# A change to a kernel

A Trainium2 kernel in raw Bass. Each change is traced through the code before it is run; then its result is given, and at the end why.

## The inputs

From the reference program:

~~~python
kernel_name = 'mk_gnn_resnorm_d1_gnn_r8_658456'
_drawn_inputs = setup_inputs
def setup_inputs(seed: int=0):
    np.random.seed(seed)
    _w = jnp.asarray
    def _rec_inputs():
        import jax
        import jax.numpy as jnp
        _gk = jax.random.key(seed)
        x = -0.0005121 + 1.001 * jax.random.normal(jax.random.fold_in(_gk, 1), (12500, 64), jnp.float32)
        src = jax.random.randint(jax.random.fold_in(_gk, 2), (400000,), 0, 12500, jnp.int32)
        dst = jnp.minimum((12500 * jax.random.uniform(jax.random.fold_in(_gk, 3), (400000,)) ** 2.0).astype(jnp.int32), 99999)
        _o = jnp.argsort(dst, stable=True)
        src = src[_o]
        dst = dst[_o]
        edge_attr_64 = -9.77346e-05 + 0.999888 * jax.random.normal(jax.random.fold_in(_gk, 12), (400000, 64), jnp.float32)
        return (x, src, dst, edge_attr_64)
    x, src, dst, edge_attr_64 = _rec_inputs()
    def _L0_gnn_setup():
        import jax, jax.numpy as jnp
        import numpy as np
        N_NODES = 6250
        N_EDGES = 100000
        NDIM_IN = 64
        EDIM = 64
        NDIM_OUT = 64
        key = jax.random.key(seed)
        ks = jax.random.split(key, 8)
        def xav(k, shape):
            fan_in, fan_out = (shape[0], shape[-1])
            std = np.sqrt(2.0) * np.sqrt(2.0 / (fan_in + fan_out))
            return jax.random.normal(k, shape, dtype=jnp.float32) * std
        return {'nfeats': jax.random.normal(ks[0], (N_NODES, NDIM_IN), dtype=jnp.float32), 'efeats': jax.random.normal(ks[1], (N_EDGES, EDIM), dtype=jnp.float32), 'W_ne': xav(ks[2], (NDIM_IN + EDIM, NDIM_OUT)), 'W_attn': xav(ks[3], (2 * NDIM_IN + EDIM, 1)), 'b_attn': jnp.zeros((1,), dtype=jnp.float32), 'W_out': xav(ks[4], (NDIM_IN + NDIM_OUT, NDIM_OUT)), 'src': jax.random.randint(ks[5], (N_EDGES,), 0, N_NODES, dtype=jnp.int64 if jax.config.jax_enable_x64 else jnp.int32), 'dst': jax.random.randint(ks[6], (N_EDGES,), 0, N_NODES, dtype=jnp.int64 if jax.config.jax_enable_x64 else jnp.int32)}
    _L0_gnn_all = _L0_gnn_setup()
    _L0_gnn_in = {k: v for k, v in _L0_gnn_all.items() if k in ('W_ne', 'W_attn', 'b_attn', 'W_out')}
    del _L0_gnn_all
    return {'x': x, 'src': src, 'dst': dst, 'edge_attr_64': edge_attr_64, 'L0_gnn_W_ne': _L0_gnn_in['W_ne'], 'L0_gnn_W_attn': _L0_gnn_in['W_attn'], 'L0_gnn_b_attn': _L0_gnn_in['b_attn'], 'L0_gnn_W_out': _L0_gnn_in['W_out']}
def setup_inputs(seed=0):
    import zlib
    import numpy as np
    out = dict(_drawn_inputs(seed))
    spreads = {}
    factors = {}
    for name, (base, spread) in spreads.items():
        noise = np.random.default_rng([zlib.crc32(name.encode()), seed]).standard_normal(out[name].shape)
        drawn = base * np.exp(spread * noise) if base else spread * noise
        out[name] = jnp.asarray(drawn.astype(out[name].dtype))
    for name, factor in factors.items():
        out[name] = (out[name] * factor).astype(out[name].dtype)
    return out
~~~

## The kernel

This version passes the check below. Parts that the changes do not touch are left out, as marked.

~~~python
from contextlib import ExitStack
import concourse.bass as bass
from concourse import mybir
F32 = mybir.dt.float32
I32 = mybir.dt.int32
U32 = mybir.dt.uint32
ALU = mybir.AluOpType
ACT = mybir.ActivationFunctionType
AX = mybir.AxisListType.X
AXY = mybir.AxisListType.XY
P = 128
J = 8
ST = P * J
RING = 10
LAG = 3
BEHIND = 2
AHEAD = 3
F = 64
XW = F + 1
EF_AT = 528
ONE_PAST = EF_AT + 8 * F
SLOT = 1056
AW = 2 * XW
SLOPE = 0.01
EPS = 1e-5
FAR = 2.0 ** 48
UNSEEN = 1e24
KEEP = 1e30
TINY = 1e-30
CB = 14
def graph_attention(nc, x, src, dst, ef, w_ne, w_att, b_att, w_out, out):
    N, E = x.shape[0], src.shape[0]
    NB = -(-N // P)
    NL = N - (NB - 1) * P
    NT = -(-E // ST)
    PL = (E - (NT - 1) * ST) // J
    TURNS = (NT - 1) // RING
    PAIRS = NB // 2
    YT = YS = 7
    TC = -(-NT // P)
    OCT = NB // 8
    NR = NB - 8 * OCT
# ... lines 43 to 47 left out
    with ctx:
        def sb(name, shape, dt=F32):
            return ctx.enter_context(nc.sbuf_tensor(name, shape, dt))
        def ps(name, shape, dt=F32):
            return ctx.enter_context(nc.psum_tensor(name, shape, dt))
        def sem(name):
            return ctx.enter_context(nc.semaphore(name))
        bounds_i = nc.dram_tensor("bounds_i", (TC * P, 2), I32, kind="Internal").ap()
        bounds_f = nc.dram_tensor("bounds_f", (TC * P, 2), F32, kind="Internal").ap()
        scores = nc.dram_tensor("scores", (2, ST), F32, kind="Internal").ap()
        ident = sb("ident", [P, P])
# ... lines 59 to 63 left out
        ba = sb("ba", [P, 1])
# ... lines 65 to 74 left out
        acc = sb("acc", [P, (NB + 1) * AW])
        accv = acc[:, :].rearrange("p (b f) -> p b f", f=AW)
        accz = acc[:, :].rearrange("p (b k w) -> p b k w", k=2, w=XW)
        node = sb("node", [P, NB + 1, 3])
        V = sb("V", [P, RING * SLOT + (J - 1) * XW + 2 * (EF_AT - J + 1) - SLOT])
        Vs = V[:, 0:RING * SLOT].rearrange("p (s w) -> p s w", w=SLOT)
        Vx = Vs[:, :, 0:J * XW].rearrange("p s (j w) -> p s j w", w=XW)
# ... lines 82 to 89 left out
        half = sb("half", [P, NT, 2])
# ... lines 91 to 96 left out
        u = sb("u", [P, 2, J])
        um = sb("um", [P, ST])
        e1 = sb("e1", [P, ST])
        zb = sb("zb", [P, ST])
        zT = dbc[:, :, :].bitcast(F32)
        pT = sb("pT", [P, 2, 512])
        nbias = sb("nbias", [P, 1])
        wnode = sb("wnode", [P, 3])
        slopes = sb("slopes", [P, 3])
        bounds = sb("bounds", [P, 3])
        cmax = sb("cmax", [P, 1])
        nn = sb("nn", [P, 1])
        ebias = sb("ebias", [P, 3])
        alpha = sb("alpha", [P, LAG + 1, 2])
        rl = sb("rl", [P, NB])
        mean = sb("mean", [P, 8])
        var = sb("var", [P, NB])
        rstd = sb("rstd", [P, NB])
        raw = acc[:, :].bitcast(I32)
        dst_t = raw[:, 0:TC * ST].rearrange("p (c e) -> p c e", c=TC)
        psE = ps("psE", [P, ST])
        psS = ps("psS", [P, ST])
        psT = ps("psT", [P, 2, 512])
        psG = ps("psG", [P, 512])
        psM = ps("psM", [P, 512])
        wa_v = psM[:, 0:2 * F].rearrange("p (k f) -> p k f", f=F)
# ... lines 123 to 129 left out
        u_in = [sem(f"u_in{r}") for r in range(2)]
# ... lines 131 to 136 left out
        lowf_in = sem("lowf_in")
# ... lines 138 to 152 left out
        y_ready = sem("y_ready")
        y_copied = sem("y_copied")
        v_free = [sem(f"v_free{s}") for s in range(RING)]
        sq_done = sem("sq_done")
        e_done = sem("e_done")
        mx_done = sem("mx_done")
        tr = [sem("tr0"), sem("tr1")]
        pt = [sem("pt0"), sem("pt1")]
        agg_half = sem("agg_half")
        agg_done = sem("agg_done")
        pt_clear = sem("pt_clear")
        merged = sem("merged")
        node_set = sem("node_set")
        wn0 = sem("wn0")
        wn1 = sem("wn1")
        prod_done = sem("prod_done")
        cmax_done = sem("cmax_done")
        nbias_done = sem("nbias_done")
        bounds_done = sem("bounds_done")
        nn_done = sem("nn_done")
        ebias_done = sem("ebias_done")
        scaled = sem("scaled")
        u_done = sem("u_done")
        all_merged = sem("all_merged")
# ... lines 177 to 180 left out
        o_read = sem("o_read")
# ... lines 182 to 190 left out
        def width(o):
            return 8 if not isinstance(o, int) or 0 <= o < OCT else NR if o == OCT else 0
        def octets(engine, octet, late):
            for o in range(4):
                octet(o, o % 2)
            with engine.Fori(2, OCT // 2) if OCT > 4 else ExitStack() as i:
                if OCT > 4:
                    octet(2 * i, 0)
                    octet(2 * i + 1, 1)
            for o in range(max(4, OCT), OCT + 1 + late):
                octet(o, o % 2)
        block = ctx.enter_context(nc.Block())
        def edge_rows(dram, t):
            return dram[bass.ds(t * ST, ST)] if not isinstance(t, int) else dram[t * ST:(t + 1) * ST]
# ... lines 205 to 207 left out
            def load_src(t, s):
                sp.dma_start(srcs[:, s, :], edge_rows(src, t).rearrange("(p j) -> p j", j=J).bitcast(U32)).then_inc(idx_in[s], 16)
            def load_ef(t, s):
                sp.dma_start(Ve[:, s, :, :], (ef[bass.ds(t * ST, ST), :]).rearrange("(p j) f -> p j f", j=J)).then_inc(ef_in[s], 16)
            def load_dst(t, r):
                sp.dma_start(dbc[:, r, :], edge_rows(dst, t).rearrange("(a e) -> a e", a=1).broadcast_to((P, ST))).then_inc(d_in[r], 16)
            def store_scores(n, r):
                sp.wait_ge(u_done, n + 1)
                sp.dma_start(scores[r, :].rearrange("(p j) -> p j", j=J), u[:, r, :]).then_inc(u_out, 16)
            def spread_scores(n, r):
                sp.wait_ge(u_out, 16 * n + 16)
                sp.dma_start(ubc[:, r, :], scores[r:r + 1, :].broadcast_to((P, ST))).then_inc(u_in[r], 16)
# ... lines 220 to 251 left out
            def step(k, s):
                t, n, r = RING * k + s, RING * k + (s - RING + LAG + 2), (s + LAG) % 2
                store_scores(n, r)
                load_dst(n, r)
                spread_scores(n, r)
                if not isinstance(k, int) or s + AHEAD < RING:
                    ahead = (s + AHEAD) % RING
                    sp.wait_ge(h_in[ahead], 16 * J * (k + (1 if s + AHEAD >= RING else 0)))
                    load_src(t + AHEAD, ahead)
                sp.wait_ge(v_free[s], k + (1 if s >= RING - BEHIND else 0))
                load_ef(t, s)
# ... lines 263 to 298 left out
        def _(pool):
# ... lines 300 to 308 left out
            def gather(s, n):
                for j in range(J):
                    nc.gpsimd.indirect_dma_start(Vx[0:n, s, j, 0:F], None, x[:, :],
                                                 bass.IndirectOffsetOnAxis(ap=srcs[0:n, s, j:j + 1], axis=0)).then_inc(h_in[s], 16)
# ... lines 313 to 331 left out
            def octet(o, par):
                w = width(o)
                pool.wait_ge(z_turned, 2 * o + 2)
                nc.gpsimd.tensor_tensor((e1, zb)[par][:, 0:w * P].rearrange("p (b k f) -> p b k f", k=2, f=F), accz[:, bass.ds(8 * o, w), :, 0:F],
                                        rl[:, bass.ds(8 * o, w)].unsqueeze(2).unsqueeze(3).broadcast_to((P, w, 2, F)), ALU.mult).then_inc(z_ready, 1)
            octets(pool, octet, 0)
        @block.scalar
        def _(act):
# ... lines 340 to 365 left out
            def y_pair(n):
                act.wait_ge(y_ready, n + 2)
                nc.scalar.copy(xsT[:, :], xT_y)
                nc.scalar.copy(y1[:, bass.ds(2 * n, 2), :].rearrange("p b f -> p (b f)"), y_out).then_inc(y_copied, 1)
            def x_pair(n):
                nc.scalar.copy(xs[:, :], xt[:, bass.ds(2 * n, 2), :].rearrange("p b f -> p (b f)")).then_inc(xs_ready, 1)
# ... lines 372 to 376 left out
            block_of = [act.alloc_register(f"b_{i}_before_act") for i in range(LAG + 1)]
            slots = [act.alloc_register(f"alpha_slot{i}_act") for i in range(LAG + 1)]
            spare = act.alloc_register("alpha_slot_spare_act")
            act.reg_mov(g, 1)
            for i in range(LAG + 1):
                act.reg_mov(slots[i], i)
                act.reg_mov(block_of[i], 0)
            def weights_out(G, i):
                act.wait_ge(tr[i], G + i)
                act.wait_ge((agg_half, agg_done)[i], G + i)
                nc.scalar.copy(pT[:, i, :], psT[:, i, :]).then_inc(pt[i], 1)
            def rescale(G):
                bb = act.snap(block_of[LAG - 1], min_val=0, max_val=NB - 1)
                sl = act.snap(slots[LAG - 1], min_val=0, max_val=LAG)
                act.wait_ge(lowf_in, 16)
                act.wait_ge(merged, G + 1)
                for i in range(2):
                    row = accv[:, bass.ds(bb + i, 1), :].rearrange("p a f -> p (a f)")
                    last = nc.scalar.mul(row, row, alpha[:, bass.ds(sl, 1), i])
                last.then_inc(scaled, 1)
            def pass_on():
                act.reg_mov(spare, act.snap(slots[LAG]))
                for i in range(LAG, 0, -1):
                    act.reg_mov(block_of[i], act.snap(block_of[i - 1]))
                    act.reg_mov(slots[i], act.snap(slots[i - 1]))
                act.reg_mov(slots[0], act.snap(spare))
                act.reg_add(g, g, 1)
            def supertile(k, s, ahead):
                t = RING * k + s
                act.reg_mov(low_block, act.snap(coming[0]))
                act.reg_mov(count, act.snap(coming[1]))
                first = act.snap(low_block, min_val=0, max_val=NB - 1)
                windows = act.snap(count, min_val=1, max_val=NB)
                if ahead:
                    act.wait_ge(d_in[s % 2], 16 * (RING // 2 * k + s // 2) + 16)
                else:
                    act.wait_ge(d_in[s % 2], 16 * (t // 2) + 32)
                with act.Fori(0, windows) as w:
                    G = act.snap(g)
                    act.reg_mov(block_of[0], first + w)
                    act.wait_ge(lowf_in, 16)
                    nc.scalar.activation(nbias[:, :], nidbias[:, bass.ds(t, 1)], ACT.Identity, bias=wshift[:, bass.ds(w, 1)]).then_inc(nbias_done, 1)
                    act.wait_ge(nbias_done, G)
                    nc.scalar.activation(psS[:, :], dbc[:, s % 2, :], ACT.Square, bias=nbias[:, 0:1], scale=FAR).then_inc(sq_done, 1)
                    rescale(G)
                    act.wait_ge(nn_done, G)
                    nc.scalar.activation(ebias[:, :], wnode[:, :], ACT.Identity, bias=nn[:, 0:1], scale=-1.0).then_inc(ebias_done, 1)
                    act.wait_ge(lowf_in, 16)
                    act.wait_ge(ebias_done, G)
                    nc.scalar.activation(alpha[:, bass.ds(act.snap(slots[0], min_val=0, max_val=LAG), 1), :].rearrange("p a k -> p (a k)"),
                                         half[:, bass.ds(t, 1), :].rearrange("p a k -> p (a k)"), ACT.Exp, scale=ebias[:, 2:3])
                    nc.scalar.activation(psE[:, :], um[:, :], ACT.Exp, bias=ebias[:, 1:2], scale=SLOPE)
                    nc.scalar.activation(zb[:, :], um[:, :], ACT.Exp, bias=ebias[:, 0:1]).then_inc(e_done, 1)
                    weights_out(G, 0)
                    weights_out(G, 1)
                    pass_on()
                if ahead:
                    act.load(coming, trip[0:1, bass.ds(2 * t + 2, 2)])
# ... lines 435 to 456 left out
            def octet(o, par):
                w, w1, w3 = width(o), width(o - 1), width(o - 3)
                if w3:
                    blk3 = bass.ds(8 * (o - 3), w3)
                    act.wait_ge(var_done, o - 2)
                    nc.scalar.activation(rstd[:, blk3], var[:, blk3], ACT.Sqrt).then_inc(std_ready, 1)
                for i in range(-(-w // 4)):
                    m = min(4, w - 4 * i)
                    act.wait_ge(z_turned, 2 * o + i + 5)
                    if i == 0:
                        act.wait_ge(o_ready, o + 1)
                    nc.scalar.copy(zT[:, par, 512 * i:512 * i + m * P], psT[:, i, 0:m * P]).then_inc(z_copied, 1)
                if w1:
                    act.wait_ge(cen_done, o)
                    nc.scalar.activation(ubc[:, 1 - par, 0:w1 * F].rearrange("p (b f) -> p b f", f=F), y0[:, bass.ds(8 * (o - 1), w1), :],
                                         ACT.Square).then_inc(sq_ready, 1)
            octets(act, octet, 3)
        @block.vector
        def _(dve):
            steps = [0]
            def step(ins):
                steps[0] += 1
                ins.then_inc(dve_step, 1)
                dve.wait_ge(dve_step, steps[0])
# ... lines 481 to 484 left out
            nc.vector.memset(Vs[:, :, ONE_PAST:ONE_PAST + 1], 0.0)
            nc.vector.memset(node[:, :, 2:3], UNSEEN)
            nc.vector.memset(node[:, NB:NB + 1, 0:2], 0.0)
            nc.vector.memset(alpha[:, :, :], 1.0)
            nc.vector.memset(slopes[:, 0:1], -1.0)
            nc.vector.memset(slopes[:, 1:2], -SLOPE)
            nc.vector.memset(slopes[:, 2:3], 0.0)
# ... lines 492 to 495 left out
            def dot(b, n, w, dest):
                step(nc.vector.tensor_tensor(prod[:, 0:n * F].rearrange("p (b f) -> p b f", f=F), xt[:, b:b + n, 0:F],
                                             wa[:, w * F:(w + 1) * F].unsqueeze(1).broadcast_to((P, n, F)), ALU.mult))
                return nc.vector.tensor_reduce(dest, prod[:, 0:n * F].rearrange("p (b f) -> p b f", f=F), AX, ALU.add)
# ... lines 500 to 519 left out
                if b + n == NB:
                    dve.wait_ge(xr_in, 16)
                step(dot(b, n, 1, node[:, b:b + n, 0]))
            step(nc.vector.tensor_scalar(node[:, 0:NB, 0], node[:, 0:NB, 0], ba[:, 0:1], -1.0, ALU.add, ALU.mult))
            step(nc.vector.tensor_scalar(node[:, 0:NB, 1], node[:, 0:NB, 0], SLOPE, None, ALU.mult))
            def edge_product(s):
                for k, rows in enumerate((Vx[:, s, :, 0:F], Ve[:, s, :, :])):
                    last = nc.vector.tensor_tensor(prod[:, k * J * F:(k + 1) * J * F].rearrange("p (j f) -> p j f", f=F), rows,
                                                   wa_v[:, k:k + 1, :].broadcast_to((P, J, F)), ALU.mult)
                return last
            def edge_score(i):
                return nc.vector.tensor_reduce(u[:, i, :], prod[:, :].rearrange("p (k j f) -> p j k f", k=2, f=F), AXY, ALU.add)
# ... lines 532 to 548 left out
            step(nc.vector.tensor_scalar(keep[:, :, :], half[:, :, :], -KEEP, KEEP, ALU.mult, ALU.add))
            dve.wait_ge(wz_copied, 1)
            nc.vector.memset(psG[:, :], 0.0).then_inc(agg_done, 1)
            nc.vector.memset(pT[:, :, :], 0.0).then_inc(pt_clear, 1)
            nc.vector.memset(psE[:, :], 0.0)
            step(nc.vector.memset(zb[:, :], 0.0))
            nc.vector.memset(psT[:, 1, :], 0.0).then_inc(tr[1], 1)
            dve.sem_inc(e_done, 1)
            dve.sem_inc(scaled, 1)
            dve.sem_inc(merged, 1)
            dve.wait_ge(acc_cleared, 2)
            dve.sem_inc(node_set, 1)
            dve.wait_ge(trip_in, 16)
# ... lines 562 to 573 left out
            def merge(G):
                tb = dve.snap(tile_of[LAG], min_val=0, max_val=NT - 1)
                bb = dve.snap(block_of[LAG], min_val=0, max_val=NB - 1)
                dve.wait_ge(scaled, G)
                dve.wait_ge(agg_done, G)
                for i in range(2):
                    row = accv[:, bass.ds(bb + i, 1), :].rearrange("p a f -> p (a f)")
                    last = nc.vector.scalar_tensor_tensor(row, psG[:, 0:AW], half[:, bass.ds(tb, 1), i], row, ALU.mult, ALU.add)
                last.then_inc(merged, 1)
            def weigh(G):
                dve.wait_ge(e_done, G)
                dve.wait_ge(tr[1], G)
                nc.vector.tensor_tensor(e1[:, :], zb[:, :], psE[:, :], ALU.max).then_inc(mx_done, 1)
            def pass_on():
                for i in range(LAG, 0, -1):
                    dve.reg_mov(tile_of[i], dve.snap(tile_of[i - 1]))
                    dve.reg_mov(block_of[i], dve.snap(block_of[i - 1]))
                dve.reg_add(g, g, 1)
            def supertile(k, s, left, y_steps=None):
                t = RING * k + s
                s2, k2 = (s + 2) % RING, k + (s + 2) // RING
                r = s % 2
                dve.reg_mov(low_block, dve.snap(coming[0]))
                dve.reg_mov(count, dve.snap(coming[1]))
                first = dve.snap(low_block, min_val=0, max_val=NB - 1)
                windows = dve.snap(count, min_val=1, max_val=NB)
                dve.reg_mov(tile_of[0], t)
                scored = 16 * (RING // 2 * k + s // 2) + 16
                with dve.Fori(0, windows) as w:
                    G = dve.snap(g)
                    dve.reg_mov(bn, first + w)
                    b = dve.snap(bn, min_val=0, max_val=NB - 1)
                    dve.reg_mov(block_of[0], b)
                    ts = bass.ds(t, 1)
                    dve.wait_ge(node_set, G)
                    dve.wait_ge(u_in[r], scored)
                    dve.wait_ge(e_done, G)
                    nc.vector.tensor_scalar(wnode[:, :], node[:, bass.ds(b, 1), :].rearrange("p a k -> p (a k)"), half[:, ts, 0], None, ALU.mult).then_inc(wn0, 1)
                    weigh(G)
                    dve.wait_ge(wn0, G)
                    nc.vector.scalar_tensor_tensor(wnode[:, :], node[:, bass.ds(b + 1, 1), :].rearrange("p a k -> p (a k)"), half[:, ts, 1], wnode[:, :],
                                                   ALU.mult, ALU.add).then_inc(wn1, 1)
                    merge(G)
                    dve.wait_ge(lowf_in, 16)
                    dve.wait_ge(mx_done, G)
                    dve.wait_ge(sq_done, G)
                    nc.vector.tensor_tensor_reduce(out=um[:, :], in0=ubc[:, r, :], in1=psS[:, :], scale=1.0, scalar=-3e38,
                                                   op0=ALU.subtract, op1=ALU.max, accum_out=cmax[:, :]).then_inc(cmax_done, 1)
                    dve.wait_ge(cmax_done, G)
                    dve.wait_ge(wn1, G)
                    nc.vector.scalar_tensor_tensor(bounds[:, :], slopes[:, :], cmax[:, 0:1], wnode[:, :], ALU.mult, ALU.add).then_inc(bounds_done, 1)
                    dve.wait_ge(bounds_done, G)
                    nc.vector.tensor_reduce(nn[:, :], bounds[:, :], AX, ALU.min).then_inc(nn_done, 1)
                    dve.wait_ge(nn_done, G)
                    nc.vector.scalar_tensor_tensor(node[:, bass.ds(b, 2), 2], keep[:, ts, :].rearrange("p a k -> p (a k)"), nn[:, 0:1], node[:, bass.ds(b, 2), 2],
                                                   ALU.add, ALU.min).then_inc(node_set, 1)
                    pass_on()
                if left >= 1:
                    dve.load(coming, trip[0:1, bass.ds(2 * t + 2, 2)])
                if left >= 2:
                    dve.wait_ge(ef_in[s2], 16 * k2 + 16)
                    dve.wait_ge(h_in[s2], 16 * J * k2 + 16 * J)
                    if y_steps is not None:
                        dve.wait_ge(y_ready, y_steps + 1)
                    edge_product(s2).then_inc(prod_done, 1)
                    dve.wait_ge(u_out, 16 * t + 16)
                    dve.wait_ge(prod_done, t + 1)
                    edge_score(r).then_inc(u_done, 1)
                    dve.wait_ge(u_done, t + 3)
            with dve.Fori(0, YT) as k:
                for s in range(RING):
                    supertile(k, s, RING, YS * k + min(s, YS))
            dve.wait_ge(y_ready, PAIRS + 2)
            with dve.Fori(YT, TURNS - 1) as k:
                for s in range(RING):
                    supertile(k, s, RING)
            for s in range(RING):
                supertile(TURNS - 1, s, RING - s)
            supertile(TURNS, 0, 0)
            for i in range(LAG):
                if i == 0:
                    weigh(dve.snap(g))
                merge(dve.snap(g))
                pass_on()
            dve.wait_ge(merged, dve.snap(g))
            step(nc.vector.tensor_scalar(rl[:, :], accv[:, 0:NB, F], TINY, None, ALU.max))
            nc.vector.reciprocal(rl[:, :], rl[:, :]).then_inc(all_merged, 1)
            dve.sem_inc(o_read, 2)
            dve.wait_ge(y_copied, PAIRS + 2)
            def octet(o, par):
                w, w1, w2 = width(o), width(o - 1), width(o - 2)
                if w:
                    rows = y0[:, bass.ds(8 * o, w), :]
                    prodv = prod[:, 0:w * F].rearrange("p (b f) -> p b f", f=F)
                    dve.wait_ge(o_ready, o + 3)
                    nc.vector.tensor_tensor(rows, rows, psE[:, par * 512:par * 512 + w * F].rearrange("p (b f) -> p b f", f=F), ALU.add).then_inc(o_read, 1)
                if w1:
                    blk1 = bass.ds(8 * (o - 1), w1)
                    dve.wait_ge(sq_ready, o)
                    nc.vector.tensor_reduce(var[:, blk1], ubc[:, 1 - par, 0:w1 * F].rearrange("p (b f) -> p b f", f=F), AX, ALU.add).then_inc(sq_summed, 1)
                if w:
                    dve.wait_ge(o_read, o + 3)
                    nc.vector.scalar_tensor_tensor(prodv, rows, 0.0, xt[:, bass.ds(8 * o, w), 0:F], ALU.max, ALU.add).then_inc(relu_done, 1)
                if w1:
                    dve.wait_ge(sq_summed, o)
                    nc.vector.tensor_scalar(var[:, blk1], var[:, blk1], 1.0 / F, EPS, ALU.mult, ALU.add).then_inc(var_done, 1)
                if w:
                    dve.wait_ge(relu_done, o + 1)
                    nc.vector.tensor_reduce(mean[:, 0:w], prodv, AX, ALU.add).then_inc(sum_done, 1)
                if w2:
                    blk2 = bass.ds(8 * (o - 2), w2)
                    dve.wait_ge(std_ready, o - 1)
                    nc.vector.reciprocal(rstd[:, blk2], rstd[:, blk2]).then_inc(rstd_done, 1)
                if w:
                    dve.wait_ge(sum_done, o + 1)
                    nc.vector.scalar_tensor_tensor(rows, mean[:, 0:w].unsqueeze(2).broadcast_to((P, w, F)), -1.0 / F, prodv, ALU.mult, ALU.add).then_inc(cen_done, 1)
                if w2:
                    dve.wait_ge(rstd_done, o - 1)
                    nc.vector.tensor_tensor(y0[:, blk2, :], y0[:, blk2, :], rstd[:, blk2].unsqueeze(2).broadcast_to((P, w2, F)), ALU.mult).then_inc(rows_ready, 1)
            octets(dve, octet, 2)
        @block.tensor
        def _(pe):
# ... lines 696 to 700 left out
            def y_turn():
                nc.tensor.transpose(xT_y, xs[:, :], ident[:, :])
            def y_multiply():
                return nc.tensor.matmul(y_out, xsT[:, :], wo_xx[:, :], start=True, stop=True)
            def y_pair(n):
                pe.wait_ge(xs_ready, n + 1)
                pe.wait_ge(y_copied, n + 1)
                y_turn()
                y_multiply().then_inc(y_ready, 1)
            g = pe.alloc_register("g_pe")
            coming = pe.alloc_register("coming_pe")
            count = pe.alloc_register("count_pe")
            slot = [pe.alloc_register(f"slot_{i}_before") for i in range(LAG)]
            for i in range(LAG):
                pe.reg_mov(slot[i], 0)
            pe.reg_mov(g, 1)
            pe.wait_ge(pt_clear, 1)
            pe.sem_inc(pt[0], 1)
            pe.sem_inc(pt[1], 1)
            pe.sem_inc(y_ready, 1)
            def turn(i):
                for j in range(4):
                    last = nc.tensor.transpose(psT[:, i, j * P:(j + 1) * P], e1[:, :].rearrange("q (p j) -> q j p", j=J)[:, 4 * i + j, :], ident[:, :])
                last.then_inc(tr[i], 1)
            def multiply(i, sv):
                for j in range(4):
                    last = nc.tensor.matmul(psG[:, 0:AW], pT[:, i, j * P:(j + 1) * P],
                                            V[:, bass.ds(sv + XW * (4 * i + j), 2 * (EF_AT - 4 * i - j))].rearrange("p (k w) -> p k w", k=2)[:, :, 0:XW],
                                            start=(i == 0 and j == 0), stop=(i == 1 and j == 3))
                last.then_inc((agg_half, agg_done)[i], 1)
            def window(turns):
                G = pe.snap(g)
                sv = pe.snap(slot[2], min_val=0, max_val=(RING - 1) * SLOT)
                pe.wait_ge(pt[0], G)
                pe.wait_ge(pt[1], G)
                if turns:
                    pe.wait_ge(mx_done, G)
                    turn(0)
                    turn(1)
                pe.wait_ge(merged, G + 1)
                multiply(0, sv)
                multiply(1, sv)
            def pass_on():
                for i in range(LAG - 1, 0, -1):
                    pe.reg_mov(slot[i], pe.snap(slot[i - 1]))
                pe.reg_add(g, g, 1)
            def supertile(t, s, ahead):
                pe.reg_mov(count, pe.snap(coming))
                windows = pe.snap(count, min_val=1, max_val=NB)
                pe.reg_mov(slot[0], s * SLOT)
                with pe.Fori(0, windows):
                    window(True)
                    pass_on()
                if ahead:
                    pe.load(coming, trip[0:1, bass.ds(2 * t + 3, 1)])
                    pe.wait_ge(agg_done, pe.snap(g))
                    pe.sem_inc(v_free[(s - BEHIND) % RING], 1)
            pe.wait_ge(trip_in, 16)
            pe.load(coming, trip[0:1, 1:2])
            with pe.Fori(0, YT) as k:
# ... lines 761 to 769 left out
                for s in range(RING):
                    supertile(RING * k + s, s, True)
            supertile(NT - 1, 0, False)
            window(True)
            pass_on()
            window(False)
            pe.sem_inc(z_turned, 4)
            pe.sem_inc(o_ready, 2)
            def octet(o, par):
                w, w1 = width(o), width(o - 1)
                if w:
                    pe.wait_ge(z_ready, o + 1)
                for i in range(-(-w // 4)):
                    pe.wait_ge(z_copied, 2 * o + i + 1)
                    m = min(4, w - 4 * i)
                    for j in range(m):
                        last = nc.tensor.transpose(psT[:, i, j * P:(j + 1) * P], (e1, zb)[par][:, (4 * i + j) * P:(4 * i + j + 1) * P], ident[:, :])
                    last.then_inc(z_turned, 1)
                if w1:
                    pe.wait_ge(o_read, o)
                    for i in range(-(-w1 // 4)):
                        pe.wait_ge(z_copied, 2 * o + i + 1)
                        for j in range(4 * i, min(w1, 4 * i + 4)):
                            last = nc.tensor.matmul(psE[:, (1 - par) * 512 + j * F:(1 - par) * 512 + (j + 1) * F], zT[:, 1 - par, j * P:(j + 1) * P],
                                                    wz[:, :], start=True, stop=True)
                    last.then_inc(o_ready, 1)
            octets(pe, octet, 1)
_INS = ['x', 'src', 'dst', 'edge_attr_64', 'L0_gnn_W_ne', 'L0_gnn_W_attn', 'L0_gnn_b_attn', 'L0_gnn_W_out']
_OUTS = [((12500, 64), 'float32')]
def kernel(**inputs):
# ... lines 800 to 805 left out
    for name in _INS:
        a = _np.ascontiguousarray(inputs[name])
        arrays[f"in_{name}_dram"] = a
        args.append(nc.dram_tensor(f"in_{name}_dram", a.shape, _mybir.dt.from_np(a.dtype), kind="ExternalInput").ap())
    for i, (shape, dtype) in enumerate(_OUTS):
        dt = _mybir.dt.from_np(_np.dtype(dtype))
        args.append(nc.dram_tensor(f"out_{i}_dram", shape, dt, kind="ExternalOutput").ap())
# ... lines 813 to 816 left out
~~~

## The check

Each version is built for the chip and then run in the instruction-level simulator with its race detector on. The run must end, and the outputs must be finite and agree with the reference within bounds. A version can fail by a data race, a semaphore race, a deadlock, NaN or inf, wrong values, a read of memory that it has not written, or a refusal by the build. The simulator fills memory that was never written with NaN and refuses most reads of bytes that still belong to an earlier tile.

## Change 1, to the kernel above

~~~diff
--- before.py
+++ after.py
@@ -13,7 +13,7 @@
 ST = P * J
 RING = 10
 LAG = 3
-BEHIND = 2
+BEHIND = 3
 AHEAD = 3
 F = 64
 XW = F + 1
@@ -75,7 +75,7 @@
         acc = sb("acc", [P, (NB + 1) * AW])
         accv = acc[:, :].rearrange("p (b f) -> p b f", f=AW)
         accz = acc[:, :].rearrange("p (b k w) -> p b k w", k=2, w=XW)
-        node = sb("node", [P, NB + 1, 3])
+        node = sb("node", [P, NB + 1, 5])
         V = sb("V", [P, RING * SLOT + (J - 1) * XW + 2 * (EF_AT - J + 1) - SLOT])
         Vs = V[:, 0:RING * SLOT].rearrange("p (s w) -> p s w", w=SLOT)
         Vx = Vs[:, :, 0:J * XW].rearrange("p s (j w) -> p s j w", w=XW)
@@ -97,16 +97,15 @@
         u = sb("u", [P, 2, J])
         um = sb("um", [P, ST])
         e1 = sb("e1", [P, ST])
-        zb = sb("zb", [P, ST])
         zT = dbc[:, :, :].bitcast(F32)
         pT = sb("pT", [P, 2, 512])
         nbias = sb("nbias", [P, 1])
-        wnode = sb("wnode", [P, 3])
+        wnode = sb("wnode", [P, 5])
         slopes = sb("slopes", [P, 3])
         bounds = sb("bounds", [P, 3])
         cmax = sb("cmax", [P, 1])
         nn = sb("nn", [P, 1])
-        ebias = sb("ebias", [P, 3])
+        dif = sb("dif", [P, 1])
         alpha = sb("alpha", [P, LAG + 1, 2])
         rl = sb("rl", [P, NB])
         mean = sb("mean", [P, 8])
@@ -114,9 +113,8 @@
         rstd = sb("rstd", [P, NB])
         raw = acc[:, :].bitcast(I32)
         dst_t = raw[:, 0:TC * ST].rearrange("p (c e) -> p c e", c=TC)
-        psE = ps("psE", [P, ST])
         psS = ps("psS", [P, ST])
-        psT = ps("psT", [P, 2, 512])
+        psT = ps("psT", [P, 4, 512])
         psG = ps("psG", [P, 512])
         psM = ps("psM", [P, 512])
         wa_v = psM[:, 0:2 * F].rearrange("p (k f) -> p k f", f=F)
@@ -155,12 +153,12 @@
         v_free = [sem(f"v_free{s}") for s in range(RING)]
         sq_done = sem("sq_done")
         e_done = sem("e_done")
-        mx_done = sem("mx_done")
+        low_done = sem("low_done")
+        lr_done = sem("lr_done")
         tr = [sem("tr0"), sem("tr1")]
         pt = [sem("pt0"), sem("pt1")]
         agg_half = sem("agg_half")
         agg_done = sem("agg_done")
-        pt_clear = sem("pt_clear")
         merged = sem("merged")
         node_set = sem("node_set")
         wn0 = sem("wn0")
@@ -170,7 +168,7 @@
         nbias_done = sem("nbias_done")
         bounds_done = sem("bounds_done")
         nn_done = sem("nn_done")
-        ebias_done = sem("ebias_done")
+        dif_done = sem("dif_done")
         scaled = sem("scaled")
         u_done = sem("u_done")
         all_merged = sem("all_merged")
@@ -332,7 +330,7 @@
             def octet(o, par):
                 w = width(o)
                 pool.wait_ge(z_turned, 2 * o + 2)
-                nc.gpsimd.tensor_tensor((e1, zb)[par][:, 0:w * P].rearrange("p (b k f) -> p b k f", k=2, f=F), accz[:, bass.ds(8 * o, w), :, 0:F],
+                nc.gpsimd.tensor_tensor((e1, um)[par][:, 0:w * P].rearrange("p (b k f) -> p b k f", k=2, f=F), accz[:, bass.ds(8 * o, w), :, 0:F],
                                         rl[:, bass.ds(8 * o, w)].unsqueeze(2).unsqueeze(3).broadcast_to((P, w, 2, F)), ALU.mult).then_inc(z_ready, 1)
             octets(pool, octet, 0)
         @block.scalar
@@ -377,19 +375,23 @@
             block_of = [act.alloc_register(f"b_{i}_before_act") for i in range(LAG + 1)]
             slots = [act.alloc_register(f"alpha_slot{i}_act") for i in range(LAG + 1)]
             spare = act.alloc_register("alpha_slot_spare_act")
+            banks = [act.alloc_register("banks_act"), act.alloc_register("banks_before_act")]
+            act.reg_mov(banks[0], 0)
+            act.reg_mov(banks[1], 2)
             act.reg_mov(g, 1)
             for i in range(LAG + 1):
                 act.reg_mov(slots[i], i)
                 act.reg_mov(block_of[i], 0)
             def weights_out(G, i):
-                act.wait_ge(tr[i], G + i)
-                act.wait_ge((agg_half, agg_done)[i], G + i)
-                nc.scalar.copy(pT[:, i, :], psT[:, i, :]).then_inc(pt[i], 1)
+                turned = act.snap(banks[1], min_val=0, max_val=2)
+                act.wait_ge(tr[i], G)
+                act.wait_ge((agg_half, agg_done)[i], G + 1)
+                nc.scalar.copy(pT[:, i, :], psT[:, bass.ds(turned + i, 1), :].rearrange("p a e -> p (a e)")).then_inc(pt[i], 1)
             def rescale(G):
                 bb = act.snap(block_of[LAG - 1], min_val=0, max_val=NB - 1)
                 sl = act.snap(slots[LAG - 1], min_val=0, max_val=LAG)
                 act.wait_ge(lowf_in, 16)
-                act.wait_ge(merged, G + 1)
+                act.wait_ge(merged, G)
                 for i in range(2):
                     row = accv[:, bass.ds(bb + i, 1), :].rearrange("p a f -> p (a f)")
                     last = nc.scalar.mul(row, row, alpha[:, bass.ds(sl, 1), i])
@@ -400,11 +402,13 @@
                     act.reg_mov(block_of[i], act.snap(block_of[i - 1]))
                     act.reg_mov(slots[i], act.snap(slots[i - 1]))
                 act.reg_mov(slots[0], act.snap(spare))
+                act.reg_mov(banks[1], act.snap(banks[0]))
                 act.reg_add(g, g, 1)
             def supertile(k, s, ahead):
                 t = RING * k + s
                 act.reg_mov(low_block, act.snap(coming[0]))
                 act.reg_mov(count, act.snap(coming[1]))
+                act.reg_mov(banks[0], 2 * (s % 2))
                 first = act.snap(low_block, min_val=0, max_val=NB - 1)
                 windows = act.snap(count, min_val=1, max_val=NB)
                 if ahead:
@@ -418,15 +422,20 @@
                     nc.scalar.activation(nbias[:, :], nidbias[:, bass.ds(t, 1)], ACT.Identity, bias=wshift[:, bass.ds(w, 1)]).then_inc(nbias_done, 1)
                     act.wait_ge(nbias_done, G)
                     nc.scalar.activation(psS[:, :], dbc[:, s % 2, :], ACT.Square, bias=nbias[:, 0:1], scale=FAR).then_inc(sq_done, 1)
+                    act.wait_ge(wn1, G)
+                    act.wait_ge(cmax_done, G)
+                    nc.scalar.activation(psS[:, :], um[:, :], ACT.Identity, bias=wnode[:, 4:5], scale=SLOPE).then_inc(low_done, 1)
+                    act.wait_ge(nn_done, G)
+                    nc.scalar.activation(dif[:, :], wnode[:, 2:3], ACT.Identity, bias=nn[:, 0:1], scale=-1.0).then_inc(dif_done, 1)
+                    act.wait_ge(lowf_in, 16)
+                    act.wait_ge(dif_done, G)
+                    nc.scalar.activation(alpha[:, bass.ds(act.snap(slots[0], min_val=0, max_val=LAG), 1), :].rearrange("p a k -> p (a k)"),
+                                         half[:, bass.ds(t, 1), :].rearrange("p a k -> p (a k)"), ACT.Exp, scale=dif[:, 0:1])
                     rescale(G)
-                    act.wait_ge(nn_done, G)
-                    nc.scalar.activation(ebias[:, :], wnode[:, :], ACT.Identity, bias=nn[:, 0:1], scale=-1.0).then_inc(ebias_done, 1)
-                    act.wait_ge(lowf_in, 16)
-                    act.wait_ge(ebias_done, G)
-                    nc.scalar.activation(alpha[:, bass.ds(act.snap(slots[0], min_val=0, max_val=LAG), 1), :].rearrange("p a k -> p (a k)"),
-                                         half[:, bass.ds(t, 1), :].rearrange("p a k -> p (a k)"), ACT.Exp, scale=ebias[:, 2:3])
-                    nc.scalar.activation(psE[:, :], um[:, :], ACT.Exp, bias=ebias[:, 1:2], scale=SLOPE)
-                    nc.scalar.activation(zb[:, :], um[:, :], ACT.Exp, bias=ebias[:, 0:1]).then_inc(e_done, 1)
+                    act.wait_ge(tr[0], G)
+                    act.wait_ge(tr[1], G)
+                    act.wait_ge(lr_done, G)
+                    nc.scalar.activation(e1[:, :], um[:, :], ACT.Exp, bias=nn[:, 0:1]).then_inc(e_done, 1)
                     weights_out(G, 0)
                     weights_out(G, 1)
                     pass_on()
@@ -485,6 +494,7 @@
             nc.vector.memset(Vs[:, :, ONE_PAST:ONE_PAST + 1], 0.0)
             nc.vector.memset(node[:, :, 2:3], UNSEEN)
             nc.vector.memset(node[:, NB:NB + 1, 0:2], 0.0)
+            nc.vector.memset(node[:, NB:NB + 1, 3:5], 0.0)
             nc.vector.memset(alpha[:, :, :], 1.0)
             nc.vector.memset(slopes[:, 0:1], -1.0)
             nc.vector.memset(slopes[:, 1:2], -SLOPE)
@@ -520,8 +530,10 @@
                 if b + n == NB:
                     dve.wait_ge(xr_in, 16)
                 step(dot(b, n, 1, node[:, b:b + n, 0]))
-            step(nc.vector.tensor_scalar(node[:, 0:NB, 0], node[:, 0:NB, 0], ba[:, 0:1], -1.0, ALU.add, ALU.mult))
+            step(nc.vector.tensor_scalar(node[:, 0:NB, 3], node[:, 0:NB, 0], ba[:, 0:1], None, ALU.add))
+            step(nc.vector.tensor_scalar(node[:, 0:NB, 0], node[:, 0:NB, 3], -1.0, None, ALU.mult))
             step(nc.vector.tensor_scalar(node[:, 0:NB, 1], node[:, 0:NB, 0], SLOPE, None, ALU.mult))
+            step(nc.vector.tensor_scalar(node[:, 0:NB, 4], node[:, 0:NB, 3], SLOPE, None, ALU.mult))
             def edge_product(s):
                 for k, rows in enumerate((Vx[:, s, :, 0:F], Ve[:, s, :, :])):
                     last = nc.vector.tensor_tensor(prod[:, k * J * F:(k + 1) * J * F].rearrange("p (j f) -> p j f", f=F), rows,
@@ -549,13 +561,13 @@
             step(nc.vector.tensor_scalar(keep[:, :, :], half[:, :, :], -KEEP, KEEP, ALU.mult, ALU.add))
             dve.wait_ge(wz_copied, 1)
             nc.vector.memset(psG[:, :], 0.0).then_inc(agg_done, 1)
-            nc.vector.memset(pT[:, :, :], 0.0).then_inc(pt_clear, 1)
-            nc.vector.memset(psE[:, :], 0.0)
-            step(nc.vector.memset(zb[:, :], 0.0))
-            nc.vector.memset(psT[:, 1, :], 0.0).then_inc(tr[1], 1)
+            for i in range(2):
+                nc.vector.memset(psT[:, i:4:2, :], 0.0).then_inc(tr[i], 1)
+            dve.wait_ge(agg_done, 1)
+            dve.sem_inc(agg_done, 1)
+            dve.sem_inc(agg_half, 2)
             dve.sem_inc(e_done, 1)
             dve.sem_inc(scaled, 1)
-            dve.sem_inc(merged, 1)
             dve.wait_ge(acc_cleared, 2)
             dve.sem_inc(node_set, 1)
             dve.wait_ge(trip_in, 16)
@@ -580,10 +592,6 @@
                     row = accv[:, bass.ds(bb + i, 1), :].rearrange("p a f -> p (a f)")
                     last = nc.vector.scalar_tensor_tensor(row, psG[:, 0:AW], half[:, bass.ds(tb, 1), i], row, ALU.mult, ALU.add)
                 last.then_inc(merged, 1)
-            def weigh(G):
-                dve.wait_ge(e_done, G)
-                dve.wait_ge(tr[1], G)
-                nc.vector.tensor_tensor(e1[:, :], zb[:, :], psE[:, :], ALU.max).then_inc(mx_done, 1)
             def pass_on():
                 for i in range(LAG, 0, -1):
                     dve.reg_mov(tile_of[i], dve.snap(tile_of[i - 1]))
@@ -597,36 +605,41 @@
                 dve.reg_mov(count, dve.snap(coming[1]))
                 first = dve.snap(low_block, min_val=0, max_val=NB - 1)
                 windows = dve.snap(count, min_val=1, max_val=NB)
+                if left >= 1:
+                    dve.wait_ge(agg_done, dve.snap(g))
+                    dve.sem_inc(v_free[(s - BEHIND) % RING], 1)
                 dve.reg_mov(tile_of[0], t)
                 scored = 16 * (RING // 2 * k + s // 2) + 16
+                if not isinstance(k, int):
+                    scored = dve.snap(scored)
                 with dve.Fori(0, windows) as w:
                     G = dve.snap(g)
                     dve.reg_mov(bn, first + w)
                     b = dve.snap(bn, min_val=0, max_val=NB - 1)
                     dve.reg_mov(block_of[0], b)
                     ts = bass.ds(t, 1)
+                    merge(G)
                     dve.wait_ge(node_set, G)
-                    dve.wait_ge(u_in[r], scored)
                     dve.wait_ge(e_done, G)
                     nc.vector.tensor_scalar(wnode[:, :], node[:, bass.ds(b, 1), :].rearrange("p a k -> p (a k)"), half[:, ts, 0], None, ALU.mult).then_inc(wn0, 1)
-                    weigh(G)
                     dve.wait_ge(wn0, G)
                     nc.vector.scalar_tensor_tensor(wnode[:, :], node[:, bass.ds(b + 1, 1), :].rearrange("p a k -> p (a k)"), half[:, ts, 1], wnode[:, :],
                                                    ALU.mult, ALU.add).then_inc(wn1, 1)
-                    merge(G)
                     dve.wait_ge(lowf_in, 16)
-                    dve.wait_ge(mx_done, G)
+                    dve.wait_ge(u_in[r], scored)
                     dve.wait_ge(sq_done, G)
                     nc.vector.tensor_tensor_reduce(out=um[:, :], in0=ubc[:, r, :], in1=psS[:, :], scale=1.0, scalar=-3e38,
                                                    op0=ALU.subtract, op1=ALU.max, accum_out=cmax[:, :]).then_inc(cmax_done, 1)
                     dve.wait_ge(cmax_done, G)
                     dve.wait_ge(wn1, G)
-                    nc.vector.scalar_tensor_tensor(bounds[:, :], slopes[:, :], cmax[:, 0:1], wnode[:, :], ALU.mult, ALU.add).then_inc(bounds_done, 1)
+                    nc.vector.scalar_tensor_tensor(bounds[:, :], slopes[:, :], cmax[:, 0:1], wnode[:, 0:3], ALU.mult, ALU.add).then_inc(bounds_done, 1)
                     dve.wait_ge(bounds_done, G)
                     nc.vector.tensor_reduce(nn[:, :], bounds[:, :], AX, ALU.min).then_inc(nn_done, 1)
                     dve.wait_ge(nn_done, G)
                     nc.vector.scalar_tensor_tensor(node[:, bass.ds(b, 2), 2], keep[:, ts, :].rearrange("p a k -> p (a k)"), nn[:, 0:1], node[:, bass.ds(b, 2), 2],
                                                    ALU.add, ALU.min).then_inc(node_set, 1)
+                    dve.wait_ge(low_done, G)
+                    nc.vector.scalar_tensor_tensor(um[:, :], um[:, :], wnode[:, 3:4], psS[:, :], ALU.add, ALU.max).then_inc(lr_done, 1)
                     pass_on()
                 if left >= 1:
                     dve.load(coming, trip[0:1, bass.ds(2 * t + 2, 2)])
@@ -651,11 +664,9 @@
                 supertile(TURNS - 1, s, RING - s)
             supertile(TURNS, 0, 0)
             for i in range(LAG):
-                if i == 0:
-                    weigh(dve.snap(g))
                 merge(dve.snap(g))
                 pass_on()
-            dve.wait_ge(merged, dve.snap(g))
+            dve.wait_ge(merged, dve.snap(g) - 1)
             step(nc.vector.tensor_scalar(rl[:, :], accv[:, 0:NB, F], TINY, None, ALU.max))
             nc.vector.reciprocal(rl[:, :], rl[:, :]).then_inc(all_merged, 1)
             dve.sem_inc(o_read, 2)
@@ -666,7 +677,7 @@
                     rows = y0[:, bass.ds(8 * o, w), :]
                     prodv = prod[:, 0:w * F].rearrange("p (b f) -> p b f", f=F)
                     dve.wait_ge(o_ready, o + 3)
-                    nc.vector.tensor_tensor(rows, rows, psE[:, par * 512:par * 512 + w * F].rearrange("p (b f) -> p b f", f=F), ALU.add).then_inc(o_read, 1)
+                    nc.vector.tensor_tensor(rows, rows, psS[:, par * 512:par * 512 + w * F].rearrange("p (b f) -> p b f", f=F), ALU.add).then_inc(o_read, 1)
                 if w1:
                     blk1 = bass.ds(8 * (o - 1), w1)
                     dve.wait_ge(sq_ready, o)
@@ -710,17 +721,18 @@
             g = pe.alloc_register("g_pe")
             coming = pe.alloc_register("coming_pe")
             count = pe.alloc_register("count_pe")
-            slot = [pe.alloc_register(f"slot_{i}_before") for i in range(LAG)]
-            for i in range(LAG):
+            slot = [pe.alloc_register(f"slot_{i}_before") for i in range(2)]
+            for i in range(2):
                 pe.reg_mov(slot[i], 0)
             pe.reg_mov(g, 1)
-            pe.wait_ge(pt_clear, 1)
+            room = pe.alloc_register("room_pe")
             pe.sem_inc(pt[0], 1)
             pe.sem_inc(pt[1], 1)
             pe.sem_inc(y_ready, 1)
-            def turn(i):
+            def turn(i, r):
                 for j in range(4):
-                    last = nc.tensor.transpose(psT[:, i, j * P:(j + 1) * P], e1[:, :].rearrange("q (p j) -> q j p", j=J)[:, 4 * i + j, :], ident[:, :])
+                    last = nc.tensor.transpose(psT[:, 2 * r + i, j * P:(j + 1) * P],
+                                               e1[:, :].rearrange("q (p j) -> q j p", j=J)[:, 4 * i + j, :], ident[:, :])
                 last.then_inc(tr[i], 1)
             def multiply(i, sv):
                 for j in range(4):
@@ -728,33 +740,35 @@
                                             V[:, bass.ds(sv + XW * (4 * i + j), 2 * (EF_AT - 4 * i - j))].rearrange("p (k w) -> p k w", k=2)[:, :, 0:XW],
                                             start=(i == 0 and j == 0), stop=(i == 1 and j == 3))
                 last.then_inc((agg_half, agg_done)[i], 1)
-            def window(turns):
+            def window(turns, r=0):
                 G = pe.snap(g)
-                sv = pe.snap(slot[2], min_val=0, max_val=(RING - 1) * SLOT)
-                pe.wait_ge(pt[0], G)
-                pe.wait_ge(pt[1], G)
+                sv = pe.snap(slot[1], min_val=0, max_val=(RING - 1) * SLOT)
                 if turns:
-                    pe.wait_ge(mx_done, G)
-                    turn(0)
-                    turn(1)
+                    free = pe.snap(room)
+                    pe.wait_ge(pt[0], free)
+                    pe.wait_ge(pt[1], free)
+                    pe.wait_ge(e_done, G + 1)
+                    turn(0, r)
+                    turn(1, r)
                 pe.wait_ge(merged, G + 1)
-                multiply(0, sv)
-                multiply(1, sv)
+                for i in range(2):
+                    pe.wait_ge(pt[i], G + 1)
+                    multiply(i, sv)
             def pass_on():
-                for i in range(LAG - 1, 0, -1):
+                for i in range(1, 0, -1):
                     pe.reg_mov(slot[i], pe.snap(slot[i - 1]))
                 pe.reg_add(g, g, 1)
+                pe.reg_add(room, g, 1)
             def supertile(t, s, ahead):
                 pe.reg_mov(count, pe.snap(coming))
                 windows = pe.snap(count, min_val=1, max_val=NB)
                 pe.reg_mov(slot[0], s * SLOT)
+                pe.reg_mov(room, pe.snap(g))
                 with pe.Fori(0, windows):
-                    window(True)
+                    window(True, s % 2)
                     pass_on()
                 if ahead:
                     pe.load(coming, trip[0:1, bass.ds(2 * t + 3, 1)])
-                    pe.wait_ge(agg_done, pe.snap(g))
-                    pe.sem_inc(v_free[(s - BEHIND) % RING], 1)
             pe.wait_ge(trip_in, 16)
             pe.load(coming, trip[0:1, 1:2])
             with pe.Fori(0, YT) as k:
@@ -770,8 +784,6 @@
                 for s in range(RING):
                     supertile(RING * k + s, s, True)
             supertile(NT - 1, 0, False)
-            window(True)
-            pass_on()
             window(False)
             pe.sem_inc(z_turned, 4)
             pe.sem_inc(o_ready, 2)
@@ -783,14 +795,14 @@
                     pe.wait_ge(z_copied, 2 * o + i + 1)
                     m = min(4, w - 4 * i)
                     for j in range(m):
-                        last = nc.tensor.transpose(psT[:, i, j * P:(j + 1) * P], (e1, zb)[par][:, (4 * i + j) * P:(4 * i + j + 1) * P], ident[:, :])
+                        last = nc.tensor.transpose(psT[:, i, j * P:(j + 1) * P], (e1, um)[par][:, (4 * i + j) * P:(4 * i + j + 1) * P], ident[:, :])
                     last.then_inc(z_turned, 1)
                 if w1:
                     pe.wait_ge(o_read, o)
                     for i in range(-(-w1 // 4)):
                         pe.wait_ge(z_copied, 2 * o + i + 1)
                         for j in range(4 * i, min(w1, 4 * i + 4)):
-                            last = nc.tensor.matmul(psE[:, (1 - par) * 512 + j * F:(1 - par) * 512 + (j + 1) * F], zT[:, 1 - par, j * P:(j + 1) * P],
+                            last = nc.tensor.matmul(psS[:, (1 - par) * 512 + j * F:(1 - par) * 512 + (j + 1) * F], zT[:, 1 - par, j * P:(j + 1) * P],
                                                     wz[:, :], start=True, stop=True)
                     last.then_inc(o_ready, 1)
             octets(pe, octet, 1)
~~~

### Trace

1. The diff, in order.
- `BEHIND` goes from 2 to 3. `node` and `wnode` widen to 5 columns. `zb` goes, and `ebias` becomes `dif`.
- `psE` (2 banks) goes and `psT` grows to 4 banks.
- `mx_done`, `pt_clear` and `ebias_done` go. `low_done`, `lr_done` and `dif_done` come.
- Pool octets use `um` for odd parity.
- ACT: `banks` registers, new `weights_out` counts, `rescale` on `merged >= G`, a second write of `psS`, and Exp into `e1`.
- DVE: node columns 3 and 4, new opening counts, `merge` first in the window, `v_free` released here, a last max into `um`, and the final `merged` wait at g-1.
- PE: two `slot` registers, a `room` register, turns into bank pair r, one tail window fewer, and tail products into `psS`.

2. Space. PSUM holds psS 2 + psT 4 + psG 1 + psM 1 = 8 banks, exactly the eight the Trainium skill gives in "PSUM — Partial Sum Buffer". SBUF loses 4096 bytes per partition for `zb` and gains 99*2*4 = 792 for `node` plus a few bytes, so it shrinks.

3. Opening counts on DVE and PE: `agg_done` 1, then a wait, then 2. `agg_half` 2, `tr[0]` = `tr[1]` = 1, `e_done` 1, `scaled` 1, `merged` 0, `node_set` 1, `pt` 1 and 1. After window G these become `e_done` G+1, `tr` G+1, `pt` G+1, `agg_done` G+2, `merged` G.

4. Window 1. DVE `merge(1)` needs scaled 1 and agg_done 1, and adds a zero `psG`. ACT Square gives sq_done 1. DVE reduces into `um` (cmax_done 1). ACT writes the low branch (low_done 1). DVE takes the max (lr_done 1). ACT `rescale(1)` needs merged 1 and sets scaled 2. Exp needs tr 1 and sets e_done 2. `weights_out(1)` needs tr 1 and agg 2, reads zeroed banks 2 and 3, and sets pt 2. PE turns with e_done 2, then waits merged 2.

5. Does PE wait for ever on merged 2? `merge(2)` is first in DVE window 2. It needs scaled 2 (given) and agg_done 2 (the opening value), so it runs. `multiply(1)` then makes agg_done 3, which `merge(3)` wants. In general `merge(G+1)` needs `rescale(G)` and `multiply(G-1)`, both earlier, so there is no cycle.

6. Which window does each stage serve? `turn(G)` takes window G. `weights_out(G)` copies turn G-1. `multiply(G)` uses `slot[1]`, the slot of window G-1. `merge(G+2)` reads it with `block_of[3]`, which is window G+2-3 = G-1. `rescale(G)` scales window G-2's row with its alpha before `merge(G+1)` adds that window. The indices agree.

7. Is `psT` overwritten before it is copied? At a supertile's first window `room` = G, so pt >= G: `weights_out(G-1)` has copied turn G-2. With one window in the previous tile, turn G-1 sits in the other pair, so pair r is free. Inside a tile, `pass_on` raises g and then sets room = g+1, so window G waits pt >= G+1, the copy of turn G-1 from the same pair. ACT's `banks[1]` holds the preceding window's pair. PE writing one pair while ACT reads the other touches different banks.

8. `pT` and `psG`. ACT overwrites `pT` half i after agg_half or agg_done reaches G+1, which is `multiply(G-1)` half i. The removed clear of `pT` is covered, because PE waits pt[i] >= G+1 and the first copy brings zeros. `psG` is rewritten only after merged G+1, past the read in `merge(G+1)`.

9. `psS` has two writes a window. Low waits `cmax_done, G`, past DVE's read of the squares. The max waits `low_done, G`. The next Square is issued by ACT after `lr_done, G`. No two engines meet in those banks.

10. `um`, `nn`, `wnode`, `e1`. ACT reads um, wnode and nn last in Exp or before it; DVE rewrites them after `wait_ge(e_done, G)` of the next window, which is that Exp. DVE's max reads `wnode[:, 3:4]` after the wn1 wait. Exp overwrites `e1` only after both `tr` reach G. `dif` is read after `dif_done, G`. The Trainium skill ("VectorE: DVE Perf Modes") warns that a fresh per-partition scalar read without a semaphore is stale; each such read here has a wait.

11. Values. Column 3 is s = dot + bias, column 0 is -s, column 4 is SLOPE*s. Low is SLOPE*um + SLOPE*s and the max is with um + s, so it is leaky(um + s). Adding nn gives the old exponent. A masked edge is at least 2^96 down, and 0.01*2^96 = 7.9e26 exceeds UNSEEN 1e24, so the exponential is 0. The largest square, about 2^123, is finite. Row NB of `node` gets 0:2, 2 and 3:5 set, so no column is unwritten. `bounds` takes `wnode[:, 0:3]`, three against three.

12. Operands. The max has one PSUM input (`psS`) and an fp32 SBUF scalar. ACT's low writes fp32 to PSUM. Memset of `psT[:, i:4:2, :]` is fp32 over banks i and i+2. All are legal for their engines.

13. `v_free`. At the start of tile t, `agg_done >= G` means `multiply(G-2)` is done, so windows through G-3 are aggregated. With single-window tiles, G-3 belongs to tile t-3, exactly the one released. Tiles 0, 1 and 2 give spare counts to slots 7, 8 and 9, and SP adds 1 for `s >= RING - BEHIND` = 7. Step t waits for a release at DVE tile t-7's start, while its scores come from that tile's end, so the wait adds no cycle.

14. Does psM suffer from the later PE? PE now leaves tile t only after `merge(G+1)`, which follows DVE's edge product of tile t. A pair issued after tile t then comes later than that read. DVE's next `y_ready` wait sits after that merge in its own order, so it can be met. The exact placing of `y_pair` is left out.

15. Tail with T windows. ACT's tail is left out and unchanged. The old counts required `rescale` at T+1 and T+2 and one `weights_out(T+1)`. The new `window(False)` at G = T+1 wants merged T+2 and pt T+2, the same copy. `merge(T+3)` wants scaled T+3 and agg_done T+3, both reached. The final wait is g-1 = T+3, which is merged's total. The transposes into banks 0 and 1 follow pt T+2.

16. Pool's `um` as a z buffer is ordered if its left-out lines wait `all_merged`, which `rl` needs in any case. `psS` products follow `z_ready`, past the last max. Any setup use of psT banks before the wider memset would also be in unseen lines.

17. Weighing. The printed lines show no cycle, race or wrong index. The riskiest new access is `turn(G)` into a reused bank pair, closed by `pe.wait_ge(pt[0], free)` with its partner for `pt[1]`. What remains is the unseen setup and the `y_pair` placing. The forecast is a pass.

Verdict before the run: it passes the check (chance of passing: 80 in 100).

### Result

The version deadlocked.

~~~text
DeadlockException: Deadlock detected!
simulate(): machine quiescent with 5 timeline(s) still parked — deadlock:
  Core 0: PE waits for DVE, DVE waits for PE.
  The program has branches, so an instruction said to be still to come may never run.
  Core 0: PE is stuck at I-11501 (EventSemaphore, just before kernel.py:739): merged (Sem185) is 70 and must be >= 71. DVE I-7020 (TensorScalarPtr, kernel.py:593) would add 1, but comes 13 instructions after I-6959, where DVE is stuck; 23 more instructions would add to it.
  Core 0: DVE is stuck at I-6959 (RegisterMove): y_ready (Sem163) is 50 and must be >= 51. PE I-10562 (Matmult, kernel.py:715) adds 1 on each pass of its loop, and PE is stuck in that loop at I-11501; 7 more instructions would add to it.
  Core 0: ACT is stuck at I-3067 (EventSemaphore, just before kernel.py:427): wn1 (Sem188) is 70 and must be >= 71. DVE I-7043 (TensorScalarPtr, kernel.py:626) would add 1, but comes 19 instructions after I-6959, where DVE is stuck; 20 more instructions would add to it.
  Core 0: PL is stuck at I-1024 (RegisterMove, just before kernel.py:309): v_free7 (Sem172) is 7 and must be >= 8. DVE I-6976 (EventSemaphore) would add 1, but comes 3 instructions after I-6959, where DVE is stuck; 1 more instruction would add to it.
  Core 0: SP is stuck at I-331 (DMACopy, kernel.py:214): u_done (Sem196) is 72 and must be >= 73. DVE I-7135 (TensorReduce, kernel.py:543) would add 1, but comes 41 instructions after I-6959, where DVE is stuck; 18 more instructions would add to it.
~~~

## Trying a fix

DVE has left its `YT` loop: I-6959 is followed after 3 instructions by the add to `v_free7`, which opens a supertile with s = 0, so it sits at `dve.wait_ge(y_ready, PAIRS + 2)`, 49 + 2 = 51. One opening count and 49 pairs give 50; the last likely comes from left-out lines after PE's `YT` loop. PE is still in tile 69, G = 70, and needs `merged` 71. The change dropped `dve.sem_inc(merged, 1)` and kept `pe.wait_ge(merged, G + 1)`, so 71 now means `merge(71)`, behind DVE's wait. ACT, Pool and SP follow DVE. The wait must stay between tile 70's first merge and its `edge_product`, which reads `psM`. Restoring the merged count would undo the new order of stages; the argument `y_steps` already places such a wait.

~~~diff
--- before.py
+++ after.py
@@ -657,8 +657,7 @@
                 for s in range(RING):
                     supertile(k, s, RING, YS * k + min(s, YS))
-            dve.wait_ge(y_ready, PAIRS + 2)
             with dve.Fori(YT, TURNS - 1) as k:
                 for s in range(RING):
-                    supertile(k, s, RING)
+                    supertile(k, s, RING, PAIRS + 1 if s == 0 else None)
             for s in range(RING):
                 supertile(TURNS - 1, s, RING - s)
~~~

`merge(71)` now runs before the wait for 51. PE then multiplies with `pt` at 71, leaves tile 69 and can give the last `y_ready`, after DVE's product of tile 69 and before that of tile 70. Passing `PAIRS + 1` yields the same count 51, and later tiles follow in DVE's order. The risk is the left-out last step, which may need a `y_copied` that ACT gives later, and a tail fault not yet reached. A pass is likely. Chance of passing: 84 in 100.

The patched version passed the check.

The run confirms that the build, the race detector and the values accept the wait at its new place; the patched version was not run on a chip. The patch cures the fault: the threshold of 51 still precedes tile 70's `edge_product`, and nothing of the change is given up. "The wait must stay between" is inexact, since it stood before that merge. Where the last `y_ready` comes from was a guess at left-out lines.

## Why change 1 failed

The rule comes from the code and the message: a wait can be met only by an increment whose own way to it does not pass through that wait. Before the change the merge of the same window supplied `merged` G + 1, and DVE ran that merge before the wait between its two `Fori` loops, so PE could finish its last window there. A chip would hang too, since the waits are in the program; not run.

The trace in hindsight. Step 14 went wrong. It said "DVE's next `y_ready` wait sits after that merge in its own order, so it can be met". That holds for the wait inside `supertile`, but not for `dve.wait_ge(y_ready, PAIRS + 2)`, which the kernel prints between the loops and the trace never quoted.

Step 5 has the same gap. It found `scaled` and `agg_done` ready for `merge(G+1)` and concluded "so there is no cycle", which is false, without listing what DVE must pass to reach the next window.

The difference between the two waits was in the printed lines. The last supertile of the first loop has `y_steps` = 7·6 + 7 = 49 and so waits for 50, while the wait at the seam asks for one increment more than any wait in the loop. Step 17 then named the `psT` bank reuse as the riskiest access, and its forecast of a pass was false. It left the `y_pair` placing open: the wait at the seam could be read in the printed lines, but the place of PE's 51st increment lies in left-out ones, so the printed lines could raise the suspicion and only the run settled it.

To carry over. When a change makes one engine need an increment from another engine's next iteration, list every wait the second engine passes before that iteration, including those standing between loops, and check each against what the first engine has yet to issue.
